# A change to a kernel

A Trainium2 kernel in raw Bass. Each change is traced through the code before it is run; then its result is given, and at the end why.

## The inputs

The reference program's inputs, by name, type and shape:

~~~text
L0_attn_x: float32 [4, 1024, 256]
L0_attn_norm1_w: float32 [256]
L0_attn_Wx: float32 [256, 256]
L0_attn_Wy: float32 [256, 256]
L0_attn_conv_w: float32 [4, 256]
L0_attn_conv_b: float32 [256]
L0_attn_Wi: float32 [256, 256]
L0_attn_Wa: float32 [256, 256]
L0_attn_lam: float32 [256]
L0_attn_Wo: float32 [256, 256]
L0_attn_norm2_w: float32 [256]
L0_attn_Wg: float32 [256, 1024]
L0_attn_Wu: float32 [256, 1024]
L0_attn_Wd: float32 [1024, 256]
L0_ffn_W1: float32 [256, 1024]
L0_ffn_b1: float32 [1024]
L0_ffn_W2: float32 [1024, 256]
L0_ffn_b2: float32 [256]
~~~

## The kernel

This version passes the check below. Parts that the changes do not touch are left out, as marked.

~~~python
from contextlib import ExitStack
import concourse.bass as bass
from concourse import mybir
FP32 = mybir.dt.float32
FP32R = mybir.dt.float32r
ACT = mybir.ActivationFunctionType
ALU = mybir.AluOpType
P = 128
T = 512
TT = T // P
TAPS = 4
LOOKBACK = TAPS - 1
RMS_EPS = 1e-6
# ... lines 14 to 16 left out
SLOTS = 2
LAG_UP = 10
LAG_DOWN = 11
DMA = 16
def griffin_mlp_kernel(nc, x, norm1_w, Wx, Wy, conv_w, conv_b, Wi, Wa, lam, Wo, norm2_w, Wg, Wu, Wd,
                       W1, b1, W2, b2, out):
    B, S, D = x.shape
    H = Wg.shape[1]
    KD = D // P
    KH = H // P
    PAIRS = TT // 2
    CHUNKS = B * S // T
    UNITS = CHUNKS * KH
    assert S == 2 * T and KD == 2 and 2 * D == T and KH == 8
    x_dram = x.rearrange("b s d -> (b s) d").rearrange("(c t p) d -> c p t d", t=TT, p=P)
    out_dram = out.rearrange("b s d -> (b s) d").rearrange("(c t p) d -> c p t d", t=2, p=P)
    ctx = ExitStack()
    with ctx:
        def sb(name, shape, dt=FP32):
            return ctx.enter_context(nc.sbuf_tensor(name, shape, dt))
        def sem(name):
            return ctx.enter_context(nc.semaphore(name))
        dram = {"x": Wx, "y": Wy, "a": Wa, "i": Wi, "o": Wo, "g": Wg, "u": Wu, "d": Wd, "1": W1, "2": W2}
        w_hi, w_lo = {}, {}
# ... lines 41 to 45 left out
        tT_hi = sb("tT_hi", [P, KD, T], FP32R)
        tT_lo = sb("tT_lo", [P, KD, T], FP32R)
        mT_hi = sb("mT_hi", [P, KD, T], FP32R)
        mT_lo = sb("mT_lo", [P, KD, T], FP32R)
# ... lines 50 to 56 left out
        uT_hi = sb("uT_hi", [P, KD, T], FP32R)
        uT_lo = sb("uT_lo", [P, KD, T], FP32R)
        xs = [sb(f"xs{i}", [P, TT, D]) for i in range(2)]
        h1 = [sb("h1_0", [P, TT, D])]
# ... lines 61 to 66 left out
        normed = sb("normed", [P, TT, D])
        xb = sb("xb", [P, KD, T])
        decay = sb("decay", [P, KD, T])
        inp = sb("inp", [P, KD, T])
# ... lines 71 to 82 left out
        NV = 16 + KH
        vec_rows = sb("vec_rows", [NV, P])
        vecs = sb("vecs", [P, NV])
        ident = sb("ident", [P, P])
        b2_rows = sb("b2_rows", [P, D])
        minus_half = sb("minus_half", [P, TT])
        half_c = sb("half_c", [P, KD])
        sp = sb("sp", [P, 5, KD])
        ss1 = sb("ss1", [P, TT])
        ss2 = sb("ss2", [P, TT])
        rstd1 = sb("rstd1", [P, TT])
        rstd2 = sb("rstd2", [P, TT])
# ... lines 95 to 97 left out
        xv = sb("xv", [P, KD, LOOKBACK + T])
        xtail = sb("xtail", [P, KD, LOOKBACK])
        h_last = sb("h_last", [P, KD])
        psum = [ctx.enter_context(nc.psum_tensor(f"psum{i}", [P, T], FP32)) for i in range(8)]
        GATE, UP, DOWN, SECOND, MIX = 0, 1, 2, 4, 6
# ... lines 103 to 108 left out
        def flat(tensor):
            return tensor[:, :, :].rearrange("p k n -> p (k n)")
        def pair_of(tile, q):
            return tile[:, 2 * q:2 * q + 2, :].rearrange("p t d -> p (t d)")
        def gate_bank(r):
# ... lines 114 to 119 stand in the diff
        b2_loaded = sem("b2_loaded")
        w_loaded = {n: sem(f"w_{n}_loaded") for n in dram}
# ... lines 122 to 126 left out
        vecs_transposed = sem("vecs_transposed")
        vecs_ready = sem("vecs_ready")
        lam_step = sem("lam_step")
# ... lines 130 to 135 stand in the diff
        rms1_rstd = sem("rms1_rstd")
        t_ready = sem("t_ready")
        tT_done = sem("tT_done")
        tT_hi_ready = sem("tT_hi_ready")
        tT_lo_ready = sem("tT_lo_ready")
# ... lines 141 to 143 left out
        xtail_saved = sem("xtail_saved")
        tap_done = sem("tap_done")
        taps_added = sem("taps_added")
        xb_hi_ready = sem("xb_hi_ready")
        xb_lo_ready = sem("xb_lo_ready")
        wa_done = sem("wa_done")
        wi_done = sem("wi_done")
        wy_done = sem("wy_done")
        tanh_a_ready = sem("tanh_a_ready")
        tanh_i_ready = sem("tanh_i_ready")
        a_ready = sem("a_ready")
        a_squared = sem("a_squared")
# ... lines 156 to 161 left out
        gy_ready = sem("gy_ready")
        hy_ready = sem("hy_ready")
        hy_hi_ready = sem("hy_hi_ready")
        hy_lo_ready = sem("hy_lo_ready")
        wo_done = sem("wo_done")
        h1_ready = sem("h1_ready")
        h1_squared = sem("h1_squared")
        rms2_ms = sem("rms2_ms")
        rms2_rstd = sem("rms2_rstd")
        u_ready = sem("u_ready")
        xh_ready = sem("xh_ready")
        uT_done = sem("uT_done")
        uT_hi_ready = sem("uT_hi_ready")
        uT_lo_ready = sem("uT_lo_ready")
# ... lines 176 to 202 left out
        def _(sync):
            def load_x(c):
# ... lines 205 to 210 stand in the diff
                               dram[n].rearrange("(k p) n -> p k n", p=P)).then_inc(w_loaded[n], DMA)
            def store_out(c):
                for q in range(PAIRS):
                    sync.wait_ge(out_ready, 4 * c + 2 * q + 2)
# ... lines 215 to 221 stand in the diff
                               src.rearrange("(k p) -> k p", p=P)).then_inc(vecs_loaded, DMA)
            sync.dma_start(vec_rows[VECS["cw"]:VECS["cw"] + TAPS * KD, :],
                           conv_w.rearrange("t (k p) -> (t k) p", p=P)).then_inc(vecs_loaded, DMA)
# ... lines 225 to 229 left out
            sync.dma_start(b2_rows[:, :], b2.partition_broadcast(P)).then_inc(b2_loaded, DMA)
# ... lines 231 to 237 left out
                store_out(c)
            for i in range(2):
# ... lines 240 to 252 stand in the diff
                nc.tensor.matmul(dst, hi, w_lo[n][:, k, :], start=False, stop=False, skip_group_check=True)
                return nc.tensor.matmul(dst, lo, w_hi[n][:, k, :], start=False, stop=stop, skip_group_check=True)
            def transposed(src, done):
                for f in range(KD):
                    for tt in range(TT):
# ... lines 258 to 263 stand in the diff
                return slice(tt * P, (tt + 1) * P)
            def split_done(*names):
                for n in names:
                    pe.wait_ge(hi_split[n], pieces[n])
                    pe.wait_ge(lo_split[n], pieces[n])
# ... lines 269 to 275 stand in the diff
            def mix_x(c):
# ... lines 277 to 282 stand in the diff
                    pe.wait_ge(x1T_lo_ready, 2 * (c - 2) + 2)
                for m in range(KD):
                    product(psum[bank + m][:, :], "a", m, mT_hi, mT_lo).then_inc(wa_done, 1)
            def mix_input(c, bank=MIX):
                for m in range(KD):
                    if bank == MIX:
                        pe.wait_ge(tanh_a_ready, 2 * c + m + 1)
                    product(psum[bank + m][:, :], "i", m, mT_hi, mT_lo).then_inc(wi_done, 1)
            def mix_y(c, bank=MIX):
                for m in range(KD):
                    if bank == MIX:
                        pe.wait_ge(tanh_i_ready, 2 * c + m + 1)
                    product(psum[bank + m][:, :], "y", m, tT_hi, tT_lo).then_inc(wy_done, 1)
            def mix_out(c, bank=MIX):
                pe.wait_ge(hy_lo_ready, 2 * c + 2)
                for tt in range(TT):
                    for k in range(KD):
                        last = product_by_tokens(half_bank(bank, tt), "o", k, mT_hi[:, k, toks(tt)],
                                                 mT_lo[:, k, toks(tt)], k == 0 and tt % 2 == 0, k == KD - 1)
                    if tt % 2:
# ... lines 303 to 310 stand in the diff
                if c + 2 < CHUNKS:
                    pe.wait_ge(tap_done, 2 * (c + 2) + 2)
                elif c + 1 < CHUNKS:
                    pe.wait_ge(uT_lo_ready, 2 * (c + 1) + 2)
# ... lines 315 to 317 left out
            def gate_up(r):
                c, m = divmod(r, KH)
# ... lines 320 to 329 stand in the diff
                    pe.wait_ge(hid_hi_ready, r - LAG_UP)
                product(up_bank(r)[:, :], "u", m, uT_hi, uT_lo).then_inc(up_done, 1)
            def down(r):
# ... lines 333 to 339 stand in the diff
                    last = product_by_tokens(half_bank(DOWN, tt), "d", m, gu_hi[:, r % SLOTS, toks(tt)],
                                             gu_lo[:, r % SLOTS, toks(tt)], m == 0 and tt % 2 == 0, m == KH - 1)
                last.then_inc(d_done, 1)
# ... lines 343 to 358 left out
            def mlp_down(w):
# ... lines 360 to 365 left out
                for tt in range(TT):
                    last = product_by_tokens(half_bank(second_bank(c), tt), "2", m, hid_hi[:, w % SLOTS, toks(tt)],
                                             hid_lo[:, w % SLOTS, toks(tt)], m == 0 and tt % 2 == 0, m == KH - 1)
                last.then_inc(e_done, 1)
            def units(r):
                return 0 <= r < UNITS
            def round_of(r):
# ... lines 373 to 390 stand in the diff
                    split_done("1", "2")
                if r == UNITS + 2:
                    mlp_down(r - LAG_DOWN)
                if units(r - LAG_UP):
# ... lines 395 to 397 left out
                if mixing and m == 0 and p >= 1:
                    mix_x(n)
                if m == 1 and 1 <= p <= CHUNKS:
# ... lines 401 to 450 stand in the diff
                    last = nc.scalar.activation(flat(decay)[:, tt * D:(tt + 1) * D], xs[c % 2][:, tt, :], ACT.Square,
                                                accum_out=ss1[:, tt:tt + 1])
                last.then_inc(x_squared, 1)
            def split_hi(dst, done, ready, c):
# ... lines 455 to 460 stand in the diff
                    act.wait_ge(hy_ready, 2 * c)
                nc.scalar.activation(xv[:, m, LOOKBACK:LOOKBACK + T], psum[MIX + m][:, :],
# ... lines 463 to 481 stand in the diff
                                         scale=0.5).then_inc(tanh_i_ready, 1)
            def exp_decay(c):
                for m in range(KD):
                    act.wait_ge(tanh_a_ready, 2 * c + m + 1)
                    nc.scalar.activation(decay[:, m, :], decay[:, m, :], ACT.Exp, bias=half_c[:, m:m + 1],
                                         scale=half_c[:, m:m + 1]).then_inc(a_ready, 1)
            def square_decay(c):
                act.wait_ge(xtail_saved, c + 1)
                for m in range(KD):
                    act.wait_ge(a_ready, 2 * c + m + 1)
                    nc.scalar.activation(xv[:, m, 0:T], decay[:, m, :], ACT.Square).then_inc(a_squared, 1)
            def gate_scale(c):
                for m in range(KD):
                    act.wait_ge(gate_room, 2 * c + m + 1)
                    nc.scalar.activation(xv[:, m, 0:T], xv[:, m, 0:T], ACT.Sqrt,
                                         scale=-0.25).then_inc(gate_ready, 1)
            def hy_hi(c):
                for m in range(KD):
                    act.wait_ge(hy_ready, 2 * c + m + 1)
                    nc.scalar.activation(mT_hi[:, m, :], gy[:, m, :], ACT.Copy).then_inc(hy_hi_ready, 1)
            def gelu_y(c, bank=MIX):
                if c >= 1:
                    act.wait_ge(hy_lo_ready, 2 * c)
                for m in range(KD):
                    act.wait_ge(wy_done, 2 * c + m + 1)
# ... lines 507 to 519 stand in the diff
                    act.wait_ge(gu_lo_ready, r - SLOTS + 1)
                nc.scalar.activation(gu_raw[:, r % SLOTS, :], gate_bank(r)[:, :],
                                     ACT.Gelu_apprx_tanh).then_inc(gelu_ready, 1)
            def relu(w):
                m = w % KH
                bank = psum[w % 2] if w + LAG_UP >= UNITS else psum[UP]
# ... lines 526 to 543 left out
            def units(r):
                return 0 <= r < UNITS
            def round_of(r):
                p, m = divmod(r, KH)
                n = p + 1
                mixing = n < CHUNKS
                if mixing and m == 1 and p >= 1:
# ... lines 551 to 574 stand in the diff
                    if m == 2:
                        xb_hi(n)
                    if m == 3:
                        tanh_decay(n)
# ... lines 579 to 590 left out
                if mixing:
                    if m == 0 and p >= 1:
                        conv_start(n, 0)
                    if m == 4 and p >= 1:
                        gate_scale(n)
# ... lines 596 to 633 stand in the diff
                round_of(r)
        @block.vector
        def _(dve):
            def split_lo(dst, hi, hi_ready, ready, c):
                for f in range(KD):
# ... lines 639 to 644 stand in the diff
                    dve.wait_ge(xhead_ready, c + 1)
# ... lines 646 to 665 stand in the diff
            def gated_input(c):
                for m in range(KD):
                    dve.wait_ge(tanh_i_ready, 2 * c + m + 1)
                    nc.vector.scalar_tensor_tensor(inp[:, m, :], inp[:, m, :], 1.0, xb[:, m, :], ALU.add,
                                                   ALU.mult).then_inc(ix_ready, 1)
            def scan_input(c, m):
                dve.wait_ge(gate_ready, 2 * c + m + 1)
                dve.wait_ge(ix_ready, 2 * c + m + 1)
                nc.vector.tensor_tensor(inp[:, m, :], inp[:, m, :], xv[:, m, 0:T], ALU.mult).then_inc(b_ready, 1)
            def scan(c, m):
                begins = c % 2 == 0
                if not begins:
                    dve.wait_ge(h_saved, 2 * c)
                dve.wait_ge(b_ready, 2 * c + m + 1)
                nc.vector.tensor_tensor_scan(xv[:, m, 0:T], decay[:, m, :], inp[:, m, :],
                                             0.0 if begins else h_last[:, m:m + 1],
                                             ALU.mult, ALU.add).then_inc(h_ready, 1)
# ... lines 683 to 694 left out
            def add_mix(c, q, bank=MIX):
                dve.wait_ge(wo_done, 2 * c + q + 1)
                nc.vector.tensor_tensor(pair_of(h1[c % 2], q), psum[bank + q][:, :], pair_of(xs[c % 2], q),
                                        ALU.add).then_inc(h1_ready, 1)
# ... lines 699 to 735 left out
            def gate_lo(r):
                dve.wait_ge(gu_hi_ready, r + 1)
                nc.vector.tensor_tensor(gu_lo[:, r % SLOTS, :], gu_raw[:, r % SLOTS, :],
                                        gu_hi[:, r % SLOTS, :].bitcast(FP32), ALU.subtract).then_inc(gu_lo_ready, 1)
# ... lines 740 to 743 left out
            def weight_lo(n, norm=None, ks=None):
                for k in range(pieces[n]) if ks is None else ks:
# ... lines 746 to 748 left out
                    if norm:
                        ins = nc.vector.scalar_tensor_tensor(dst, src, vec(norm, k), hi, ALU.mult, ALU.subtract)
                    else:
                        ins = nc.vector.tensor_tensor(dst, src, hi, ALU.subtract)
                    ins.then_inc(lo_split[n], 1)
            def units(r):
                return 0 <= r < UNITS
            def scan_both(c):
                for k in range(KD):
                    scan_input(c, k)
                for k in range(KD):
# ... lines 760 to 793 stand in the diff
                if m == 2 and first:
                    split_lo(x1T_lo, x1T_hi, x1T_hi_ready, x1T_lo_ready, f)
                if m == 2 and p == 1:
                    convolve(n, 2)
# ... lines 798 to 843 left out
            def lam_stepped(ins):
                nonlocal steps
# ... lines 846 to 855 stand in the diff
            lam_stepped(nc.vector.tensor_scalar(z, e, 2.0, None, ALU.add))
            lam_stepped(nc.vector.reciprocal(s, z))
# ... lines 858 to 893 stand in the diff
            for r in range(KH, UNITS + 2 * KH + 5):
# ... lines 895 to 912 stand in the diff
            def head(c):
                if c >= 1:
                    pool.wait_ge(hy_ready, 2 * c)
                if c % 2 == 0:
                    nc.gpsimd.memset(xv[:, :, 0:LOOKBACK], 0.0).then_inc(xhead_ready, 1)
                else:
                    pool.wait_ge(xtail_saved, c)
                    nc.gpsimd.tensor_copy(xv[:, :, 0:LOOKBACK], xtail[:, :, :]).then_inc(xhead_ready, 1)
            def tail(c):
                pool.wait_ge(xhead_ready, c + 1)
                pool.wait_ge(xraw_ready, 2 * c + 2)
# ... lines 924 to 931 stand in the diff
            def add_x_h1(c):
                pool.wait_ge(u_ready, 4 * c + 4)
                for q in range(PAIRS):
                    total = pair_of(h1[c % 2], q)
                    nc.gpsimd.tensor_tensor(total, total, pair_of(xs[c % 2], q), ALU.add).then_inc(xh_ready, 1)
# ... lines 937 to 956 left out
            def weight_hi(n, norm=None, ks=None):
                pool.wait_ge(w_loaded[n], DMA)
                for k in range(pieces[n]) if ks is None else ks:
                    nc.gpsimd.tensor_scalar(piece(flat(w_hi[n]), n, k), piece(raw_of[n], n, k),
                                            vec(norm, k) if norm else 1.0, 0.0,
                                            ALU.mult, ALU.add).then_inc(hi_split[n], 1)
            def round_of(r):
                p, m = divmod(r, KH)
                n, f, s = p + 1, p - 1, p - 2
                mixing, first, second = n < CHUNKS, 0 <= f < CHUNKS, 0 <= s < CHUNKS
                if mixing and p >= 1:
                    if m == 0:
                        head(n)
                    if m == 1:
# ... lines 971 to 976 stand in the diff
                if m == 3 and second:
                    for q in range(PAIRS):
# ... lines 979 to 981 left out
                if mixing:
# ... lines 983 to 986 left out
                    if m == 7:
                        if n + 1 < CHUNKS:
                            norm_t(n + 1)
                        add_x_h1(n)
            nc.gpsimd.memset(ident[:, :], 0.0).then_inc(ident_zero, 1)
            nc.gpsimd.memset(minus_half[:, :], -0.5)
# ... lines 993 to 1014 stand in the diff
                round_of(r)
# ... lines 1016 to 1037 left out
~~~

## The check

Each version is built for the chip and then run in the instruction-level simulator with its race detector on. The run must end, and the outputs must be finite and agree with the reference within bounds. A version can fail by a data race, a semaphore race, a deadlock, NaN or inf, wrong values, a read of memory that it has not written, or a refusal by the build. The simulator fills memory that was never written with NaN and refuses most reads of bytes that still belong to an earlier tile.

## Change 1, to the kernel above

~~~diff
--- before.py
+++ after.py
@@ -114,6 +114,14 @@
             return psum[SECOND] if r < KH and r % 2 else psum[GATE]
         def up_bank(r):
             return psum[SECOND + 1] if r < KH and r % 2 else psum[UP]
+        def squares_done(c):
+            return c + 2
+        def half(q):
+            return slice(q * (T // 2), (q + 1) * (T // 2))
+        def pair_bank(bank, q):
+            return psum[bank + q][:, :].rearrange("p (f t) -> p f t", f=KD)
+        def taps_done(c, step, m):
+            return m * LOOKBACK + step + 1 if c == 0 else 6 * c + step * KD + m + 1
         def second_bank(c):
             return DOWN if c == CHUNKS - 1 else SECOND
         vecs_loaded = sem("vecs_loaded")
@@ -130,6 +138,7 @@
         lam_abs = sem("lam_abs")
         lam_exp = sem("lam_exp")
         x_loaded = [sem(f"x_loaded{i}") for i in range(2)]
+        x0_loaded = [sem(f"x0_loaded{q}") for q in range(PAIRS)]
         out_stored = [sem(f"out_stored{i}") for i in range(2)]
         x_squared = sem("x_squared")
         rms1_ms = sem("rms1_ms")
@@ -205,6 +214,10 @@
                 sync.dma_start(xs[c % 2][:, :, :],
                                x_dram[c:c + 1, :, :, :].rearrange("c p t d -> (c p) t d")
                                ).then_inc(x_loaded[c % 2], DMA)
+            def load_first_x(q):
+                sync.dma_start(xs[0][:, 2 * q:2 * q + 2, :],
+                               x_dram[0:1, :, 2 * q:2 * q + 2, :].rearrange("c p t d -> (c p) t d")
+                               ).then_inc(x0_loaded[q], DMA)
             def load_w(n):
                 kt = dram[n].shape[0] // P
                 sync.dma_start(raw_of[n].rearrange("p (k n) -> p k n", k=kt),
@@ -215,7 +228,8 @@
                     at = c * PAIRS + q
                     sync.dma_start(out_dram[at:at + 1, :, :, :].rearrange("c p t d -> (c p) t d"),
                                    rows[c % 2][:, 2 * q:2 * q + 2, :]).then_inc(out_stored[c % 2], DMA)
-            load_x(0)
+            for q in range(PAIRS):
+                load_first_x(q)
             for src, name, n in ((norm1_w, "n1", KD), (conv_b, "cb", KD), (lam, "lam", KD),
                                  (norm2_w, "n2", KD), (b1, "b1", KH)):
                 sync.dma_start(vec_rows[VECS[name]:VECS[name] + n, :],
@@ -240,13 +254,14 @@
                 sync.wait_ge(out_stored[i], CHUNKS // 2 * PAIRS * DMA)
         @block.tensor
         def _(pe):
+            def product_step(dst, n, m, k, hi, lo):
+                cols = slice(m * P, (m + 1) * P)
+                nc.tensor.matmul(dst, w_hi[n][:, k, cols], hi[:, k, :], start=(k == 0), stop=False)
+                nc.tensor.matmul(dst, w_hi[n][:, k, cols], lo[:, k, :], start=False, stop=False)
+                return nc.tensor.matmul(dst, w_lo[n][:, k, cols], hi[:, k, :], start=False, stop=(k == KD - 1))
             def product(dst, n, m, hi, lo):
-                cols = slice(m * P, (m + 1) * P)
                 for k in range(KD):
-                    nc.tensor.matmul(dst, w_hi[n][:, k, cols], hi[:, k, :], start=(k == 0), stop=False)
-                    nc.tensor.matmul(dst, w_hi[n][:, k, cols], lo[:, k, :], start=False, stop=False)
-                    last = nc.tensor.matmul(dst, w_lo[n][:, k, cols], hi[:, k, :],
-                                            start=False, stop=(k == KD - 1))
+                    last = product_step(dst, n, m, k, hi, lo)
                 return last
             def product_by_tokens(dst, n, k, hi, lo, start, stop):
                 nc.tensor.matmul(dst, hi, w_hi[n][:, k, :], start=start, stop=False, skip_group_check=True)
@@ -258,6 +273,15 @@
                         last = nc.tensor.transpose(psum[MIX + f][:, tt * P:(tt + 1) * P],
                                                    src[:, tt, f * P:(f + 1) * P], ident[:, :])
                     last.then_inc(done, 1)
+            def transposed_by_pairs(src, ready, done, bank, fillers):
+                for q in range(PAIRS):
+                    pe.wait_ge(ready, 2 * q + 2)
+                    for tt in (2 * q, 2 * q + 1):
+                        for f in range(KD):
+                            last = nc.tensor.transpose(pair_bank(bank, q)[:, f, (tt % 2) * P:(tt % 2 + 1) * P],
+                                                       src[:, tt, f * P:(f + 1) * P], ident[:, :])
+                    last.then_inc(done, 1)
+                    keep_running(fillers[q], DOWN)
             def half_bank(bank, tt):
                 return psum[bank + tt // 2][:, (tt % 2) * D:(tt % 2 + 1) * D]
             def toks(tt):
@@ -269,7 +293,7 @@
             def transpose_t(c):
                 if c == 1:
                     pe.wait_ge(tap_done, 2)
-                elif c >= 2:
+                else:
                     pe.wait_ge(uT_lo_ready, 2 * c)
                 pe.wait_ge(t_ready, 4 * c + 4)
                 transposed(normed, tT_done)
@@ -277,6 +301,22 @@
                 pe.wait_ge(tT_lo_ready, 2 * c + 2)
                 for m in range(KD):
                     product(psum[MIX + m][:, :], "x", m, tT_hi, tT_lo).then_inc(wx_done, 1)
+            def first_decay(bank):
+                for k in range(KD):
+                    pe.wait_ge(xb_lo_ready, k + 1)
+                    for m in range(KD):
+                        last = product_step(psum[bank + m][:, :], "a", m, k, mT_hi, mT_lo)
+                        if k == KD - 1:
+                            last.then_inc(wa_done, 1)
+            def first_out(bank):
+                for q in range(PAIRS):
+                    for k in range(KD):
+                        if q == 0:
+                            pe.wait_ge(hy_lo_ready, k + 1)
+                        for tt in (2 * q, 2 * q + 1):
+                            last = product_by_tokens(half_bank(bank, tt), "o", k, mT_hi[:, k, toks(tt)],
+                                                     mT_lo[:, k, toks(tt)], k == 0 and tt % 2 == 0, k == KD - 1)
+                    last.then_inc(wo_done, 1)
             def mix_decay(c, bank=MIX):
                 pe.wait_ge(xb_lo_ready, 2 * c + 2)
                 if c >= 2:
@@ -303,8 +343,6 @@
                         last.then_inc(wo_done, 1)
             def transpose_u(c):
                 pe.wait_ge(u_ready, 4 * c + 4)
-                if c == 0:
-                    pe.wait_ge(tap_done, 4)
                 transposed(normed, uT_done)
             def transpose_x1(c):
                 pe.wait_ge(x1_ready, 4 * c + 4)
@@ -320,10 +358,15 @@
                 if m == 0:
                     pe.wait_ge(uT_lo_ready, 2 * c + 2)
                 if r == 1:
-                    pe.wait_ge(tanh_a_ready, 4)
+                    pe.wait_ge(h1_ready, 2)
                 elif r >= 2:
                     pe.wait_ge(gelu_ready, r - 1 if r < KH else r)
+                if r == 0:
+                    split_done("g")
                 product(gate_bank(r)[:, :], "g", m, uT_hi, uT_lo).then_inc(gate_done, 1)
+                if r == 0:
+                    mix_x(1)
+                    split_done("u")
                 if r >= 2:
                     pe.wait_ge(gu_ready, r - 1 if r < KH else r)
                 if r > LAG_UP:
@@ -333,7 +376,7 @@
                 c, m = divmod(r, KH)
                 pe.wait_ge(gu_lo_ready, r + 1)
                 if r == 0:
-                    pe.wait_ge(tanh_i_ready, 4)
+                    pe.wait_ge(gy_ready, 2 * KD)
                 elif m == 0:
                     pe.wait_ge(s1_ready, 2 * c)
                 for tt in range(TT):
@@ -373,18 +416,30 @@
                 p, m = divmod(r, KH)
                 n = p + 1
                 mixing = n < CHUNKS
+                if r == KH:
+                    down(r - 1)
                 if units(r):
                     gate_up(r)
+                if r == 0:
+                    pe.wait_ge(gy_ready, KD)
+                    mix_y(1, bank=DOWN)
+                if r == 2:
+                    mix_decay(1)
+                    mix_input(1)
+                if r == 6:
+                    mix_out(1)
                 if mixing and m == 0 and p >= 1:
                     transpose_t(n)
                 if mixing and m == 3 and p >= 1:
                     mix_decay(n)
-                if mixing and m == 7:
+                if mixing and m == 7 and p >= 1:
                     transpose_u(n)
                 if r == 1:
                     split_done("d")
-                if units(r - 1):
+                if units(r - 1) and r != KH:
                     down(r - 1)
+                if r == 7:
+                    transpose_u(1)
                 if mixing and m == 3 and p >= 1:
                     mix_input(n)
                 if r == LAG_UP:
@@ -401,50 +456,51 @@
                     transpose_x1(p - 1)
                 if mixing and m == 4 and p >= 1:
                     mix_y(n)
-                if mixing and m == 5:
+                if mixing and m == 5 and p >= 1:
                     mix_out(n)
             def keep_running(times, bank):
                 for _ in range(times):
                     nc.tensor.matmul(psum[bank][:, 0:P], ident[:, :], ident[:, :], start=True, stop=True)
             pe.wait_ge(ident_ready, 1)
+            keep_running(10, SECOND)
+            pe.wait_ge(vecs_loaded, 6 * DMA)
+            nc.tensor.transpose(psum[UP][:, 0:NV], vec_rows[:, :], ident[0:NV, 0:NV]).then_inc(vecs_transposed, 1)
             keep_running(8, SECOND)
-            pe.wait_ge(vecs_loaded, 6 * DMA)
-            nc.tensor.transpose(psum[GATE][:, 0:NV], vec_rows[:, :], ident[0:NV, 0:NV]).then_inc(vecs_transposed, 1)
-            keep_running(14, SECOND)
-            transpose_t(0)
-            keep_running(5, SECOND)
+            transposed_by_pairs(normed, t_ready, tT_done, MIX, (6, 9))
             split_done("x")
             mix_x(0)
+            keep_running(36, SECOND)
+            split_done("a")
+            pe.wait_ge(vecs_ready, 1)
+            first_decay(GATE)
+            split_done("i")
+            mix_input(0, bank=SECOND)
+            transpose_t(1)
             split_done("y")
             mix_y(0, bank=DOWN)
-            transpose_t(1)
-            keep_running(9, SECOND)
-            split_done("a", "i")
-            pe.wait_ge(vecs_ready, 1)
-            mix_decay(0, bank=GATE)
-            mix_input(0, bank=SECOND)
-            mix_x(1)
-            pe.wait_ge(gy_ready, KD)
-            mix_y(1, bank=DOWN)
             pe.wait_ge(tanh_a_ready, KD)
             keep_running(28, GATE)
             split_done("o")
-            mix_out(0, bank=GATE)
             pe.wait_ge(tanh_i_ready, KD)
-            keep_running(24, SECOND)
-            transpose_u(0)
-            mix_decay(1, bank=SECOND)
-            pe.wait_ge(gy_ready, 2 * KD)
-            mix_input(1, bank=DOWN)
-            split_done("g", "u")
+            first_out(SECOND)
+            pe.wait_ge(gy_ready, KD)
+            keep_running(16, DOWN)
+            transposed_by_pairs(normed, u_ready, uT_done, GATE, (6, 10))
+            pe.wait_ge(uT_lo_ready, 2)
             for r in range(ROUNDS):
                 round_of(r)
         @block.scalar
         def _(act):
+            def square_first_x():
+                for q in range(PAIRS):
+                    act.wait_ge(x0_loaded[q], DMA)
+                    for tt in (2 * q, 2 * q + 1):
+                        last = nc.scalar.activation(flat(decay)[:, tt * D:(tt + 1) * D], xs[0][:, tt, :], ACT.Square,
+                                                    accum_out=ss1[:, tt:tt + 1])
+                    last.then_inc(x_squared, 1)
             def square_x(c):
-                act.wait_ge(x_loaded[c % 2], (c // 2 + 1) * DMA)
-                if c >= 1:
-                    act.wait_ge(rms1_ms, c)
+                act.wait_ge(x_loaded[c % 2], (c // 2 + c % 2) * DMA)
+                act.wait_ge(rms1_ms, squares_done(c - 1))
                 if c >= 2:
                     act.wait_ge(h_ready, 2 * c)
                 for tt in range(TT):
@@ -455,6 +511,10 @@
                 for f in range(KD):
                     act.wait_ge(done, 2 * c + f + 1)
                     nc.scalar.activation(dst[:, f, :], psum[MIX + f][:, :], ACT.Copy).then_inc(ready, 1)
+            def split_hi_by_pairs(dst, bank, done, ready):
+                for q in range(PAIRS):
+                    act.wait_ge(done, q + 1)
+                    nc.scalar.activation(dst[:, :, half(q)], pair_bank(bank, q), ACT.Copy).then_inc(ready, 1)
             def conv_start(c, m):
                 act.wait_ge(wx_done, 2 * c + m + 1)
                 if c >= 1:
@@ -463,19 +523,19 @@
                                      ACT.Copy).then_inc(xraw_ready, 1)
                 nc.scalar.activation(xb[:, m, :], psum[MIX + m][:, :], ACT.Identity, bias=vec("cb", m),
                                      scale=vec("cw", LOOKBACK * KD + m)).then_inc(tap_done, 1)
-            def xb_hi(c):
-                for m in range(KD):
-                    act.wait_ge(taps_added, 6 * c + 4 + m + 1)
+            def xb_hi(c, ms=range(KD)):
+                for m in ms:
+                    act.wait_ge(taps_added, taps_done(c, LOOKBACK - 1, m))
                     nc.scalar.activation(mT_hi[:, m, :], xb[:, m, :], ACT.Copy).then_inc(xb_hi_ready, 1)
             def tanh_decay(c, bank=MIX):
-                act.wait_ge(x_squared, max(c + 1, 2))
+                act.wait_ge(x_squared, squares_done(max(c, 1)))
                 for m in range(KD):
                     act.wait_ge(wa_done, 2 * c + m + 1)
                     nc.scalar.activation(decay[:, m, :], psum[bank + m][:, :], ACT.Tanh,
                                          scale=0.5).then_inc(tanh_a_ready, 1)
             def tanh_input(c, bank=MIX):
                 if c >= 1:
-                    act.wait_ge(h1_squared, c)
+                    act.wait_ge(h1_squared, squares_done(c - 1))
                 for m in range(KD):
                     act.wait_ge(wi_done, 2 * c + m + 1)
                     nc.scalar.activation(inp[:, m, :], psum[bank + m][:, :], ACT.Tanh,
@@ -507,13 +567,26 @@
                     nc.scalar.activation(gy[:, m, :], psum[bank + m][:, :],
                                          ACT.Gelu_apprx_tanh).then_inc(gy_ready, 1)
             def square_h1(c):
-                if c >= 1:
-                    act.wait_ge(rms2_ms, c)
+                act.wait_ge(rms2_ms, squares_done(c - 1))
                 for tt in range(TT):
                     act.wait_ge(h1_ready, 2 * c + tt // 2 + 1)
                     last = nc.scalar.activation(flat(inp)[:, tt * D:(tt + 1) * D], h1[c % 2][:, tt, :], ACT.Square,
                                                 accum_out=ss2[:, tt:tt + 1])
                 last.then_inc(h1_squared, 1)
+            def square_first_h1():
+                for q in range(PAIRS):
+                    act.wait_ge(h1_ready, q + 1)
+                    for tt in (2 * q, 2 * q + 1):
+                        last = nc.scalar.activation(flat(inp)[:, tt * D:(tt + 1) * D], h1[0][:, tt, :], ACT.Square,
+                                                    accum_out=ss2[:, tt:tt + 1])
+                    last.then_inc(h1_squared, 1)
+            def first_norm_u():
+                act.wait_ge(tT_done, 4)
+                for q in range(PAIRS):
+                    act.wait_ge(rms2_rstd, q + 1)
+                    for tt in (2 * q, 2 * q + 1):
+                        nc.scalar.activation(normed[:, tt, :], h1[0][:, tt, :], ACT.Copy,
+                                             scale=rstd2[:, tt:tt + 1]).then_inc(u_ready, 1)
             def gelu_gate(r):
                 act.wait_ge(gate_done, r + 1)
                 if r >= SLOTS:
@@ -551,24 +624,33 @@
                     conv_start(n, 1)
                 if 1 <= p <= CHUNKS and m == 2:
                     split_hi(x1T_hi, x1T_done, x1T_hi_ready, p - 1)
-                if mixing and m == 6:
+                if mixing and m == 6 and p >= 1:
                     square_h1(n)
                 if units(r):
                     gelu_gate(r)
                 if mixing and p == 0:
                     if m == 0:
+                        conv_start(n, 0)
+                        conv_start(n, 1)
+                        gelu_y(n, bank=DOWN)
+                    if m == 1:
+                        weight_hi("2")
+                        xb_hi(n)
+                    if m == 2:
+                        tanh_decay(n)
                         exp_decay(n)
+                        tanh_input(n)
                         square_decay(n)
                         act.preload_act_table(ACT.Gelu_apprx_tanh)
-                    if m == 2:
+                    if m == 3:
                         gate_scale(n)
                         act.preload_act_table(ACT.Gelu_apprx_tanh)
-                    if m == 1:
+                    if m == 4:
                         weight_hi("1")
-                    if m == 3:
-                        weight_hi("2")
-                    if m == 4:
+                    if m == 5:
                         hy_hi(n)
+                    if m == 6:
+                        square_h1(n)
                 if mixing and p >= 1:
                     if m == 0:
                         split_hi(tT_hi, tT_done, tT_hi_ready, n)
@@ -596,38 +678,38 @@
                         act.preload_act_table(ACT.Gelu_apprx_tanh)
                     if m == 6 and n + 1 < CHUNKS:
                         square_x(n + 1)
-            square_x(0)
+            square_first_x()
+            act.wait_ge(vecs_transposed, 1)
+            nc.scalar.activation(vecs[:, :], psum[UP][:, 0:NV], ACT.Copy).then_inc(vecs_ready, 1)
             act.wait_ge(vecs_ready, 1)
             nc.scalar.activation(sp[:, 0, :], vecs[:, VECS["lam"]:VECS["lam"] + KD], ACT.Abs).then_inc(lam_abs, 1)
             act.wait_ge(lam_abs, 1)
             nc.scalar.activation(sp[:, 1, :], sp[:, 0, :], ACT.Exp, scale=-1.0).then_inc(lam_exp, 1)
             weight_hi("x", "n1")
-            split_hi(tT_hi, tT_done, tT_hi_ready, 0)
-            square_x(1)
+            split_hi_by_pairs(tT_hi, MIX, tT_done, tT_hi_ready)
+            weight_hi("y", "n1")
             conv_start(0, 0)
             conv_start(0, 1)
-            gelu_y(0, bank=DOWN)
-            xb_hi(0)
-            split_hi(tT_hi, tT_done, tT_hi_ready, 1)
+            weight_hi("a")
+            xb_hi(0, [0])
+            weight_hi("i")
+            square_x(1)
+            xb_hi(0, [1])
             weight_hi("g", "n2")
             tanh_decay(0, bank=GATE)
-            weight_hi("o")
             act.wait_ge(consts_ready, 1)
             exp_decay(0)
-            square_decay(0)
             tanh_input(0, bank=SECOND)
             gate_scale(0)
             act.preload_act_table(ACT.Gelu_apprx_tanh)
+            gelu_y(0, bank=DOWN)
+            weight_hi("o")
+            hy_hi(0)
+            split_hi(tT_hi, tT_done, tT_hi_ready, 1)
+            square_first_h1()
             weight_hi("u", "n2")
-            hy_hi(0)
-            conv_start(1, 0)
-            conv_start(1, 1)
-            gelu_y(1, bank=DOWN)
-            square_h1(0)
-            xb_hi(1)
-            split_hi(uT_hi, uT_done, uT_hi_ready, 0)
-            tanh_decay(1, bank=SECOND)
-            tanh_input(1, bank=DOWN)
+            first_norm_u()
+            split_hi_by_pairs(uT_hi, GATE, uT_done, uT_hi_ready)
             act.wait_ge(lo_split["g"], pieces["g"])
             act.wait_ge(lo_split["u"], pieces["u"])
             for r in range(ROUNDS):
@@ -639,6 +721,24 @@
                     dve.wait_ge(hi_ready, 2 * c + f + 1)
                     nc.vector.tensor_tensor(dst[:, f, :], psum[MIX + f][:, :], hi[:, f, :].bitcast(FP32),
                                             ALU.subtract).then_inc(ready, 1)
+            def split_lo_by_pairs(dst, hi, bank, hi_ready, ready):
+                for q in range(PAIRS):
+                    dve.wait_ge(hi_ready, q + 1)
+                    nc.vector.tensor_tensor(dst[:, :, half(q)], pair_bank(bank, q), hi[:, :, half(q)].bitcast(FP32),
+                                            ALU.subtract).then_inc(ready, 1)
+            def first_norm_t():
+                for q in range(PAIRS):
+                    dve.wait_ge(rms1_rstd, q + 1)
+                    for tt in (2 * q, 2 * q + 1):
+                        nc.vector.tensor_scalar(normed[:, tt, :], xs[0][:, tt, :], rstd1[:, tt:tt + 1], None,
+                                                ALU.mult).then_inc(t_ready, 1)
+            def squared_decay():
+                dve.wait_ge(xtail_saved, 1)
+                for m in range(KD):
+                    dve.wait_ge(a_ready, m + 1)
+                    nc.vector.tensor_tensor(xv[:, m, 0:T], decay[:, m, :], decay[:, m, :],
+                                            ALU.mult).then_inc(a_squared, 1)
+                    room(0, [m])
             def convolve_half(c, step, m):
                 tap = LOOKBACK - 1 - step
                 if step == 0:
@@ -646,20 +746,20 @@
                     dve.wait_ge(xraw_ready, 2 * c + m + 1)
                     dve.wait_ge(tap_done, 2 * c + m + 1)
                 else:
-                    dve.wait_ge(taps_added, 6 * c + (step - 1) * KD + m + 1)
+                    dve.wait_ge(taps_added, taps_done(c, step - 1, m))
                 nc.vector.scalar_tensor_tensor(
                     xb[:, m, :], xv[:, m, tap:tap + T], vec("cw", tap * KD + m), xb[:, m, :],
                     ALU.mult, ALU.add).then_inc(taps_added, 1)
             def convolve(c, step):
                 for m in range(KD):
                     convolve_half(c, step, m)
-            def xb_lo(c):
-                for m in range(KD):
+            def xb_lo(c, ms=range(KD)):
+                for m in ms:
                     dve.wait_ge(xb_hi_ready, 2 * c + m + 1)
                     nc.vector.tensor_tensor(mT_lo[:, m, :], xb[:, m, :], mT_hi[:, m, :].bitcast(FP32),
                                             ALU.subtract).then_inc(xb_lo_ready, 1)
-            def room(c):
-                for m in range(KD):
+            def room(c, ms=range(KD)):
+                for m in ms:
                     dve.wait_ge(a_squared, 2 * c + m + 1)
                     nc.vector.tensor_scalar(xv[:, m, 0:T], xv[:, m, 0:T], 1.0, -GATE_FLOOR, ALU.subtract,
                                             ALU.min).then_inc(gate_room, 1)
@@ -760,34 +860,43 @@
                     scan(c, k)
             def first_period(r):
                 n = 1
-                if r == 1:
+                if r == 3:
                     room(n)
-                if r == 6:
+                if r == 4:
+                    for k in range(KD):
+                        scan_input(n, k)
+                if r == 7:
                     for q in range(PAIRS):
                         add_mix(n, q)
                 gate_times_up(r)
                 if r == 0:
+                    convolve(n, 0)
+                if r == 1:
+                    convolve(n, 1)
+                if r == 3:
                     gated_input(n)
                 if r == 4:
+                    for k in range(KD):
+                        scan(n, k)
+                gate_lo(r)
+                if r == 1:
+                    convolve(n, 2)
+                    xb_lo(n)
+                if r == 2:
+                    weight_lo("2")
+                if r == 4:
                     gated(n)
+                if r == 5:
                     hy_lo(n)
                 if r == 7:
-                    split_lo(uT_lo, uT_hi, uT_hi_ready, uT_lo_ready, n)
-                gate_lo(r)
-                if r == 2:
                     weight_lo("1", ks=[0])
-                if r == 3:
-                    scan_both(n)
-                if r == 4:
-                    weight_lo("1", ks=[1])
-                if r == 5:
-                    weight_lo("2", ks=[0])
-                if r == 6:
-                    weight_lo("2", ks=[1])
             def round_of(r):
                 p, m = divmod(r, KH)
                 n, f, s = p + 1, p - 1, p - 2
                 mixing, first, second = n < CHUNKS, 0 <= f < CHUNKS, 0 <= s < CHUNKS
+                if r == KH:
+                    split_lo(uT_lo, uT_hi, uT_hi_ready, uT_lo_ready, 1)
+                    weight_lo("1", ks=[1])
                 if m == 1 and first:
                     normalise(f, 0, 0, x1_ready)
                     normalise(f, 0, 1, x1_ready)
@@ -846,10 +955,9 @@
                 steps += 1
                 ins.then_inc(lam_step, 1)
                 dve.wait_ge(lam_step, steps)
-            dve.wait_ge(vecs_transposed, 1)
-            nc.vector.tensor_copy(vecs[:, :], psum[0][:, 0:NV]).then_inc(vecs_ready, 1)
-            dve.wait_ge(vecs_ready, 1)
+            first_norm_t()
             weight_lo("x", "n1")
+            split_lo_by_pairs(tT_lo, tT_hi, MIX, tT_hi_ready, tT_lo_ready)
             lams = vecs[:, VECS["lam"]:VECS["lam"] + KD]
             e, z, s, poly = (sp[:, i, :] for i in (1, 2, 3, 4))
             dve.wait_ge(lam_exp, 1)
@@ -858,36 +966,36 @@
             lam_stepped(nc.vector.tensor_tensor(s, s, e, ALU.mult))
             lam_stepped(nc.vector.tensor_tensor(z, s, s, ALU.mult))
             lam_stepped(nc.vector.tensor_scalar(poly, z, 1.0 / 17.0, None, ALU.mult))
-            for odd in range(15, 1, -2):
+            for odd in range(15, 5, -2):
+                lam_stepped(nc.vector.scalar_tensor_tensor(poly, poly, 1.0 / odd, z, ALU.add, ALU.mult))
+            for step in range(LOOKBACK):
+                convolve_half(0, step, 0)
+            convolve_half(0, 0, 1)
+            weight_lo("a")
+            xb_lo(0, [0])
+            convolve_half(0, 1, 1)
+            convolve_half(0, 2, 1)
+            weight_lo("i")
+            xb_lo(0, [1])
+            for odd in range(5, 1, -2):
                 lam_stepped(nc.vector.scalar_tensor_tensor(poly, poly, 1.0 / odd, z, ALU.add, ALU.mult))
             lam_stepped(nc.vector.scalar_tensor_tensor(poly, poly, 1.0, s, ALU.add, ALU.mult))
             lam_stepped(nc.vector.tensor_scalar(z, lams, 0.0, -0.5 * C_CONST, ALU.max, ALU.mult))
             nc.vector.scalar_tensor_tensor(half_c[:, :], poly, -C_CONST, z, ALU.mult,
                                            ALU.add).then_inc(consts_ready, 1)
-            split_lo(tT_lo, tT_hi, tT_hi_ready, tT_lo_ready, 0)
             weight_lo("y", "n1")
-            weight_lo("a")
-            weight_lo("i")
-            for step in range(LOOKBACK):
-                convolve(0, step)
-            xb_lo(0)
-            split_lo(tT_lo, tT_hi, tT_hi_ready, tT_lo_ready, 1)
-            weight_lo("g", "n2")
-            weight_lo("o")
-            room(0)
+            squared_decay()
             gated_input(0)
             scan_both(0)
+            weight_lo("o")
             gated(0)
             hy_lo(0)
+            for q in range(PAIRS):
+                add_mix(0, q, bank=SECOND)
+            weight_lo("g", "n2")
+            split_lo(tT_lo, tT_hi, tT_hi_ready, tT_lo_ready, 1)
+            split_lo_by_pairs(uT_lo, uT_hi, GATE, uT_hi_ready, uT_lo_ready)
             weight_lo("u", "n2")
-            convolve_half(1, 0, 0)
-            add_mix(0, 0, bank=GATE)
-            convolve_half(1, 0, 1)
-            add_mix(0, 1, bank=GATE)
-            convolve(1, 1)
-            convolve(1, 2)
-            xb_lo(1)
-            split_lo(uT_lo, uT_hi, uT_hi_ready, uT_lo_ready, 0)
             weight_lo("d")
             for r in range(KH):
                 first_period(r)
@@ -895,18 +1003,27 @@
                 round_of(r)
         @block.gpsimd
         def _(pool):
+            def first_rms(ss, squared, ms_done, rstd, rstd_ready):
+                for q in range(PAIRS):
+                    tiles = slice(2 * q, 2 * q + 2)
+                    pool.wait_ge(squared, q + 1)
+                    nc.gpsimd.tensor_scalar(rstd[:, tiles], ss[:, tiles], 1.0 / D, RMS_EPS, ALU.mult,
+                                            ALU.add).then_inc(ms_done, 1)
+                    pool.wait_ge(ms_done, q + 1)
+                    nc.gpsimd.tensor_tensor(rstd[:, tiles], rstd[:, tiles], minus_half[:, tiles],
+                                            ALU.pow).then_inc(rstd_ready, 1)
             def rms(c, ss, squared, ms_done, rstd, rstd_ready):
-                pool.wait_ge(squared, c + 1)
+                pool.wait_ge(squared, squares_done(c))
                 nc.gpsimd.tensor_scalar(rstd[:, :], ss[:, :], 1.0 / D, RMS_EPS, ALU.mult,
                                         ALU.add).then_inc(ms_done, 1)
-                pool.wait_ge(ms_done, c + 1)
+                pool.wait_ge(ms_done, squares_done(c))
                 nc.gpsimd.tensor_tensor(rstd[:, :], rstd[:, :], minus_half[:, :], ALU.pow).then_inc(rstd_ready, 1)
             def norm_t(c):
                 if c == 1:
                     pool.wait_ge(tT_done, 2)
                 elif c >= 2:
                     pool.wait_ge(uT_done, 2 * c)
-                pool.wait_ge(rms1_rstd, c + 1)
+                pool.wait_ge(rms1_rstd, squares_done(c))
                 for tt in range(TT):
                     nc.gpsimd.tensor_scalar(normed[:, tt, :], xs[c % 2][:, tt, :], rstd1[:, tt:tt + 1], 0.0,
                                             ALU.mult, ALU.add).then_inc(t_ready, 1)
@@ -924,8 +1041,8 @@
                 nc.gpsimd.tensor_copy(xtail[:, :, :], xv[:, :, T:T + LOOKBACK]).then_inc(xtail_saved, 1)
             def norm_u(c):
                 rms(c, ss2, h1_squared, rms2_ms, rstd2, rms2_rstd)
-                pool.wait_ge(tT_done, 2 * max(c, 1) + 2)
-                pool.wait_ge(rms2_rstd, c + 1)
+                pool.wait_ge(tT_done, 2 * c + 2)
+                pool.wait_ge(rms2_rstd, squares_done(c))
                 for tt in range(TT):
                     nc.gpsimd.tensor_scalar(normed[:, tt, :], h1[c % 2][:, tt, :], rstd2[:, tt:tt + 1], 0.0,
                                             ALU.mult, ALU.add).then_inc(u_ready, 1)
@@ -971,6 +1088,8 @@
                         tail(n)
                 if r < UNITS:
                     gate_hi(r)
+                if r == 2:
+                    add_x_h1(0)
                 if m == 0 and first:
                     for q in range(PAIRS):
                         ln_scale(f, 0, q)
@@ -993,22 +1112,16 @@
             pool.wait_ge(ident_zero, 1)
             nc.gpsimd.affine_select(out=ident[:, :], in_=ident[:, :], compare_op=ALU.not_equal, fill=1.0,
                                     base=0, pattern=[[-1, P]], channel_multiplier=1).then_inc(ident_ready, 1)
-            rms(0, ss1, x_squared, rms1_ms, rstd1, rms1_rstd)
-            norm_t(0)
             head(0)
-            pool.wait_ge(vecs_ready, 1)
-            weight_hi("y", "n1")
-            weight_hi("a")
-            weight_hi("i")
+            first_rms(ss1, x_squared, rms1_ms, rstd1, rms1_rstd)
+            pool.wait_ge(t_ready, 4)
             rms(1, ss1, x_squared, rms1_ms, rstd1, rms1_rstd)
             norm_t(1)
             tail(0)
-            pool.wait_ge(xb_lo_ready, KD)
+            head(1)
+            first_rms(ss2, h1_squared, rms2_ms, rstd2, rms2_rstd)
             weight_hi("d")
-            head(1)
             tail(1)
-            norm_u(0)
-            add_x_h1(0)
             pool.wait_ge(b2_loaded, DMA)
             pool.wait_ge(lo_split["u"], pieces["u"])
             for r in range(CHUNKS * KH + 2 * KH + 5):
~~~

### Trace

1. Diff inventory, in order.
- Helpers: `squares_done(c) = c + 2`, `half`, `pair_bank` (a bank seen as [P, 2, 256]), `taps_done`. New semaphores `x0_loaded[0..1]`.
- Sync: chunk 0 of `xs[0]` arrives in two DMAs on `x0_loaded`.
- PE: `product_step`, `transposed_by_pairs`, `first_decay`, `first_out`; reordered prologue; chunk 1 mixing moved into rounds 0, 2, 6, 7; `vecs` transpose moved to `psum[UP]`.
- ACT: `square_first_x`, `split_hi_by_pairs`, `square_first_h1`, `first_norm_u`, the `vecs` copy, `weight_hi` for y, a, i; reordered rounds 0 to 6.
- DVE: `split_lo_by_pairs`, `first_norm_t`, `squared_decay`, reordered taps, prologue and `first_period`; `split_lo(uT_lo, ..., 1)` moved to `r == KH`.
- Pool: `first_rms`, new counts, `add_x_h1(0)` at round 2; `weight_hi` of y, a, i and two waits removed.

2. Square counts. `square_first_x` increments `x_squared` twice, each later `square_x` once, so chunk c ends at c+2: 2, 3, 4. `rms(1)` waits 3; `first_rms` gives `rms1_ms` 2, which `square_x(1)` awaits before overwriting `ss1`. `rms2_ms` and `h1_squared` count alike. The counts agree.

3. Loads. `x_loaded[0]` now starts with chunk 2: `c // 2 + c % 2` gives 1 for c=1, 1 for c=2, 2 for c=3, matching each parity. Chunk 0 readers on DVE start after `rms1_rstd`, downstream of `x0_loaded`.

4. Does `rms(1)` overwrite `rstd1` while DVE reads it? `pool.wait_ge(t_ready, 4)` stands before it, and DVE raises `t_ready` to 4 only after its four scaled writes. `norm_t(1)` then waits `tT_done` 2 before overwriting `normed`.

5. `vecs`. PE writes `psum[UP]`, ACT waits `vecs_transposed` and copies. DVE no longer waits `vecs_ready` itself. Its lambda reads follow `dve.wait_ge(lam_exp, 1)`, raised after ACT's own `vecs_ready` wait. Its first use is `weight_lo("x", "n1")`, whose wait is among left-out lines; it subtracts a high part that ACT makes after `vecs_ready`. PE waits `vecs_ready` before `first_decay` overwrites bank 1.

6. Pair transposes. q=0 fills bank 6, with f at 256f and tt at 128(tt%2); q=1 fills bank 7. ACT copies [P,2,256] to `dst[:, :, half(q)]`, columns 0–255 then 256–511. DVE subtracts after `hi_ready` q+1. While ACT reads 7, DVE reads 6; PE at q=1 writes 7 while ACT reads 6. `mix_x(0)` waits `tT_lo_ready` 2. Shapes and banks are disjoint as the PSUM page demands.

7. Taps. Chunk 0 increments run m=0 steps 0,1,2 (1,2,3), then m=1 (4,5,6). `taps_done(0, 2, 0)=3`, `(0,2,1)=6`, `(0,1,1)=5`. Chunk 1 step 2 gives 11 and 12. `xhead_ready` comes from `head(0)`, now ahead of Pool's first wait.

8. `first_decay(GATE)`: banks 0 and 1, each started at k=0, so no second start clears an open group. It reads `mT_*[:, k]` after `xb_lo_ready` k+1. `first_out(SECOND)`: bank 4 sees tt=0 k=0 with start, tt=1 k=0 without (bits clear, overwrite), then k=1 adds. The Trainium skill's PSUM page gives that as a sound idiom for disjoint columns. `tanh_i_ready` 2 frees banks 4 and 5.

9. `decay`: `square_x(1)` uses it as scratch before `tanh_decay(0)`, which awaits `x_squared` 3 on the same engine. `squared_decay` writes `xv[:, m, 0:T]` after the DVE taps and after `xtail_saved` 1; the tail columns T..T+2 are untouched anyway. `room(0, [m])` waits `a_squared` m+1. ACT's increments of it for chunk 1 come much later, after `hy_ready`.

10. Does `split_hi(tT_hi, ..., 1)` destroy chunk 0 before `mix_y(0)`? ACT first runs `gelu_y(0)`, waiting `wy_done` 2. MIX was freed for `transpose_t(1)` by `tap_done` 2.

11. Prologue waits as a graph. ACT `gate_scale(0)` needs DVE `squared_decay`, which needs `xtail_saved` 1 from Pool after `norm_t(1)`; that needs `x_squared` 3, earlier on ACT. PE's `transpose_t(1)` needs `t_ready` 8, then `mix_y(0)` feeds `gelu_y(0)`, then `weight_hi("o")`, DVE `weight_lo("o")`, `gated(0)`, `hy_hi(0)`, `first_out`, `add_mix(0)`. Pool `head(1)` waits `hy_ready` 2, then `first_rms` serves `first_norm_u`. No back edge appears.

12. `square_first_h1` writes `inp` while `scan` may read it? `h1_ready` comes from `add_mix`, which waits `wo_done`, downstream of `hy_ready` and the scans. `first_norm_u` waits `tT_done` 4 before `normed`. Banks 0 and 1 for the uT pairs are free after `tanh_a_ready` 2.

13. Rounds 0 to 2. Bank 0 is free at `uT_lo_ready` 2. `mix_x(1)` waits `tT_lo_ready` 4. `mix_y(1)` writes 2 and 3 after `gy_ready` 2; `down(0)` waits `gy_ready` 4. Round 1 takes 4 and 5 after `h1_ready` 2. Round 2 `mix_decay(1)` waits `xb_lo_ready` 4 from DVE round 1, whose `xb_hi` is ACT round 1; `mix_input(1)` waits `tanh_a_ready` 3, 4 from ACT round 2, whose `gelu_gate(2)` needs only work already issued. `xb_hi(1)` overwrites `mT_hi` after taps that follow `add_mix(0)`, hence after `first_out`.

14. Rounds 3 to 7. `room(1)` at 3, `gate_scale(1)` on ACT 3, scan at 4, `hy_hi` and `hy_lo` at 5, `mix_out(1)` at 6. `square_h1(1)` on ACT 6 waits DVE round 7's `add_mix`, which needs `gate_lo(6)`, hence Pool's `gate_hi(6)`. The place of `norm_u(1)` is left out (983 to 986); the block stands after `gate_hi` in its round, and no printed line puts it before round 6. `transpose_u(1)` follows `gate_up(7)`, so `uT` has been read.

15. Round 8. `down(7)` waits `gu_lo_ready` 8; DVE then splits uT first, and `gate_up(8)` and `transpose_t(2)` wait `uT_lo_ready` 4. No cycle.

16. `add_x_h1(0)` at Pool round 2 waits `u_ready` 4, after ACT read `h1[0]`. Reload of `xs[0]` and the order of raw weight loads are in left-out sync lines. Weights "2" then "1" are completed by round 8, and `split_done("1", "2")` follows at `LAG_UP`.

17. Weighing. No printed line gives a race, wrong count or cycle. The riskiest new access is `square_x(1)` and `tanh_decay(0)` sharing `decay` with Pool's new counts, closed by `act.wait_ge(x_squared, squares_done(max(c, 1)))`. Residual doubt lies in the left-out load order and `norm_u` placement. A pass is forecast.

Verdict before the run: it passes the check (chance of passing: 77 in 100).

### Result

The version passed the check. It also gave the right result on a Trainium2 chip.

## Why change 1 passed

A near version deadlocked:

~~~text
DeadlockException: Deadlock detected!
simulate(): machine quiescent with 68 timeline(s) still parked — deadlock:
  core 0 I-142: parked on SemWait { wait: SyncWait { sync_type: semaphore, id: 149, ant_name: Some("t_ready"), wait_mode: sem_ge_imm, wait_value: Some(2), wait_reg: None }, receive_overhead_ns: 29 }
  core 0 I-4242: parked on SemWait { wait: SyncWait { sync_type: semaphore, id: 147, ant_name: Some("rms1_ms"), wait_mode: sem_ge_imm, wait_value: Some(1), wait_reg: None }, receive_overhead_ns: 8 }
[cut]
~~~

From that version to this one:

~~~diff
--- before.py
+++ after.py
@@ -679,5 +679,7 @@
                     if m == 6 and n + 1 < CHUNKS:
                         square_x(n + 1)
-            square_x(0)
+            square_first_x()
+            act.wait_ge(vecs_transposed, 1)
+            nc.scalar.activation(vecs[:, :], psum[UP][:, 0:NV], ACT.Copy).then_inc(vecs_ready, 1)
             act.wait_ge(vecs_ready, 1)
             nc.scalar.activation(sp[:, 0, :], vecs[:, VECS["lam"]:VECS["lam"] + KD], ACT.Abs).then_inc(lam_abs, 1)
@@ -685,28 +687,28 @@
             nc.scalar.activation(sp[:, 1, :], sp[:, 0, :], ACT.Exp, scale=-1.0).then_inc(lam_exp, 1)
             weight_hi("x", "n1")
-            split_hi(tT_hi, tT_done, tT_hi_ready, 0)
-            square_x(1)
+            split_hi_by_pairs(tT_hi, MIX, tT_done, tT_hi_ready)
+            weight_hi("y", "n1")
             conv_start(0, 0)
             conv_start(0, 1)
-            gelu_y(0, bank=DOWN)
-            xb_hi(0)
-            split_hi(tT_hi, tT_done, tT_hi_ready, 1)
+            weight_hi("a")
+            xb_hi(0, [0])
+            weight_hi("i")
+            square_x(1)
+            xb_hi(0, [1])
+            weight_hi("g", "n2")
             tanh_decay(0, bank=GATE)
-            weight_hi("o")
             act.wait_ge(consts_ready, 1)
             exp_decay(0)
-            square_decay(0)
             tanh_input(0, bank=SECOND)
             gate_scale(0)
             act.preload_act_table(ACT.Gelu_apprx_tanh)
+            gelu_y(0, bank=DOWN)
+            weight_hi("o")
             hy_hi(0)
-            conv_start(1, 0)
-            conv_start(1, 1)
-            gelu_y(1, bank=DOWN)
-            square_h1(0)
-            xb_hi(1)
-            split_hi(uT_hi, uT_done, uT_hi_ready, 0)
-            tanh_decay(1, bank=SECOND)
-            tanh_input(1, bank=DOWN)
+            split_hi(tT_hi, tT_done, tT_hi_ready, 1)
+            square_first_h1()
+            weight_hi("u", "n2")
+            first_norm_u()
+            split_hi_by_pairs(uT_hi, GATE, uT_done, uT_hi_ready)
             act.wait_ge(lo_split["g"], pieces["g"])
             act.wait_ge(lo_split["u"], pieces["u"])
~~~

The first square is the easiest place to break. Pool's `first_rms` starts with `pool.wait_ge(squared, q + 1)`, so `x_squared` must reach 1 before `rms1_ms` can. The new `square_x` has `act.wait_ge(rms1_ms, squares_done(c - 1))`; for c=0 that is `squares_done(-1)` = 1. Chunk 0 must therefore not go through it. The prologue's `square_first_x()` waits only on `x0_loaded[q]` and raises `x_squared` twice.

The near version kept `square_x(0)` there. Its `x_loaded` wait asks for 0 and passes, then ACT waits for `rms1_ms` 1 while Pool waits for `x_squared` 1. The message shows `rms1_ms` with value 1 at I-4242, and `t_ready` with value 2 at I-142: PE's first pair wait, which DVE feeds only after `rms1_rstd`. That ACT and Pool form the cycle is read from the code; the message prints no Pool wait.

The near version also lacked the ACT copy that raises `vecs_ready`. The next line, `act.wait_ge(vecs_ready, 1)`, would likely have stopped it too (not run alone).

The rule, from the code and message: a wait needs an increment that does not itself depend on that wait. The old guard `if c >= 1:` skipped this wait for c=0 in the earlier kernel.

The trace in hindsight. The forecast was right. Step 2 decided it: `square_first_x` gives 2 and later chunks give 3, 4, so the waits of `rms`, `square_x` and `tanh_decay` agree. It did not say that `squares_done(-1)` is 1, nor that the removed guard makes the call `square_first_x()` essential; the wait graph of step 11 begins later, at `gate_scale(0)`. The startup cycle was thus closed only by implication, and step 17 named the `decay` sharing as riskiest instead.

One detail of step 7 is false: `head(0)` does not stand ahead of Pool's first wait, since `pool.wait_ge(ident_zero, 1)` comes before it; Pool's own memset raises that semaphore, so the conclusion holds. Steps 5, 14 and 16 rested partly on left-out lines (the wait in `weight_lo`, the place of `norm_u(1)`, the load order). The pass settles those doubts for the simulator, and the chip run gave the right result.

To carry over. When a first-chunk variant replaces a guarded call and the `c >= 1` guard becomes a formula such as `squares_done(c - 1)`, evaluate it at c=0 and check that no prologue call still reaches that wait before its increment can come.
